# A change to a kernel

A Trainium2 kernel in raw Bass. Each change is traced through the code before it is run; then its result is given, and at the end why.

## The inputs

From the reference program:

~~~python
kernel_name = 'mk_adj_ffn_d4_adj_256_5ec9c3'
~~~

The reference program's inputs, by name, type and shape:

~~~text
x: float32 [1024, 256]
adj: int32 [1024, 1024]
L0_gnn_neigh: float32 [1024, 256]
L0_gnn_edge_emb: float32 [100000, 32]
L0_gnn_Wx1: float32 [256, 32]
L0_gnn_bx1: float32 [32]
L0_gnn_Wx2: float32 [32, 32]
L0_gnn_bx2: float32 [32]
L0_gnn_Wn1: float32 [256, 32]
L0_gnn_bn1: float32 [32]
L0_gnn_Wn2: float32 [32, 32]
L0_gnn_bn2: float32 [32]
L0_gnn_We: float32 [32, 32]
L0_gnn_be: float32 [32]
L0_gnn_Wv: float32 [256, 128]
L0_gnn_bv: float32 [128]
L0_gnn_Wfe: float32 [32, 128]
L0_gnn_bfe: float32 [128]
L0_gnn_Wfx: float32 [256, 128]
L0_gnn_bfx: float32 [128]
L0_ffn_gate_w: float32 [256, 16]
L0_ffn_gate_b: float32 [16]
L0_ffn_w1: float32 [16, 256, 512]
L0_ffn_b1: float32 [16, 512]
L0_ffn_w2: float32 [16, 512, 256]
L0_ffn_b2: float32 [16, 256]
L0_ffn_gamma: float32 [256]
L0_ffn_beta: float32 [256]
L1_gnn_W: float32 [256, 256]
L1_gnn_a_src: float32 [4, 64]
L1_gnn_a_dst: float32 [4, 64]
L1_ffn_gate_w: float32 [256, 8]
L1_ffn_gate_b: float32 [8]
L1_ffn_W1: float32 [8, 256, 512]
L1_ffn_b1: float32 [8, 512]
L1_ffn_W2: float32 [8, 512, 256]
L1_ffn_b2: float32 [8, 256]
L2_gnn_w1: float32 [256, 256]
L2_gnn_w2: float32 [256, 256]
L2_gnn_w3: float32 [256, 256]
L2_gnn_bias: float32 [256]
L2_ffn_Wr: float32 [256, 8]
L2_ffn_W1s: float32 [256, 1024]
L2_ffn_b1s: float32 [1024]
L2_ffn_W2s: float32 [1024, 256]
L2_ffn_b2s: float32 [256]
L2_ffn_W1p: float32 [8, 256, 1024]
L2_ffn_b1p: float32 [8, 1024]
L2_ffn_W2p: float32 [8, 1024, 256]
L2_ffn_b2p: float32 [8, 256]
L3_gnn_W: float32 [256, 256]
L3_gnn_a: float32 [512, 1]
L3_gnn_wtrans: float32 [512, 256]
L3_ffn_gate_w: float32 [256, 16]
L3_ffn_gate_b: float32 [16]
L3_ffn_w1: float32 [16, 256, 512]
L3_ffn_w2: float32 [16, 256, 512]
L3_ffn_w3: float32 [16, 512, 256]
~~~

## The kernel

This version passes the check below. Parts that the changes do not touch are left out, as marked.

~~~python
import concourse.bass as bass
from concourse import mybir
from contextlib import ExitStack
P = 128
N = 1024
NT = N // P
D = 256
DC = D // P
EPS = 1e-5
MASKED = -1e30
UN_NARROW, UN_WIDE = 4, 2
HEAD = 2
def build(nc, A, out):
    F32, BF16, I32, U32 = mybir.dt.float32, mybir.dt.bfloat16, mybir.dt.int32, mybir.dt.uint32
    F32R = mybir.dt.float32r
    ALU, ACT, AX = mybir.AluOpType, mybir.ActivationFunctionType, mybir.AxisListType
    def max_tiles(experts):
        return (2 * N + experts * (P - 1)) // P
    def loop_tiles(experts, un):
        return -(-max_tiles(experts) // un) * un
    SLOTS = max(loop_tiles(16, UN_NARROW), loop_tiles(8, UN_WIDE)) * P
    xn_rows = nc.dram_tensor("xn_rows", [N, D], F32, kind="Internal").ap()
    OWN = 2 * N
    y_rows = nc.dram_tensor("y_rows", [OWN + SLOTS, D], F32, kind="Internal").ap()
    top = ExitStack()
    with top:
        def keep(name, shape, dt=F32):
            return top.enter_context(nc.sbuf_tensor(name, shape, dt))
        x = keep("x", [P, NT, D])
        xn = keep("xn", [P, NT, D + 1])
        xnT = keep("xnT", [P, DC, N])
        neg = keep("neg", [P, NT, N])
# ... lines 33 to 42 stand in the diff
        power = keep("power", [P, NT, 1])
        wts = keep("wts", [P, 2, NT])
        etab = keep("etab", [1, 32], I32)
        more = keep("more", [1, 1], I32)
        table = keep("table", [P, 32 + UN_NARROW], U32)
        dest = keep("dest", [P, 32], U32)
# ... lines 49 to 55 stand in the diff
        sems = []
        class Phase:
            def __init__(self, name, side="left"):
                self.name, self.side, self.ctx = name, side, ExitStack()
            def __enter__(self):
                return self
            def sb(self, name, shape, dt=F32):
                return self.ctx.enter_context(nc.sbuf_tensor(f"{self.name}_{name}", shape, dt, side=self.side))
# ... lines 64 to 74 left out
            def link(ins):
                count[0] += 1
                ins.then_inc(sem, 1)
                eng.wait_ge(sem, count[0])
            return link
        def bc(ap, shape):
            return ap.to_broadcast(shape)
# ... lines 82 to 88 left out
        def norm_vector(dve, link, var_ready, rstd_ready, xn_ready):
# ... lines 90 to 96 left out
            for t in range(NT):
                nc.vector.tensor_scalar(xn[:, t, 0:D], x[:, t, :], mean_var[:, t, 0:1], rstd[:, t, :],
                                        ALU.subtract, ALU.mult).then_inc(xn_ready, 1)
        def rouse(ps, count):
            for n in range(count):
                nc.tensor.matmul(ps, ones_b[:, :], ones_b[:, :], start=True, stop=True)
        def norm_tensor(pe, tps, xn_ready, tp_ready, xnT_ready, idle=0):
            rouse(tps[1][:, 0, :], idle)
# ... lines 105 to 116 left out
        class RowNorm:
# ... lines 118 to 133 left out
            def norm(self, dve, t):
                dve.wait_ge(self.rstd_ready, t + 1)
                nc.vector.tensor_scalar(xn[:, t, 0:D], x[:, t, :], mean_var[:, t, 0:1], rstd[:, t, :],
                                        ALU.subtract, ALU.mult).then_inc(self.xn_ready, 1)
            def turn(self, pe, t):
                n = len(self.tp)
                pe.wait_ge(self.xn_ready, t + 1)
                if t >= n:
                    pe.wait_ge(self.xnT_ready, t - n + 1)
                for c in range(DC):
                    ins = nc.tensor.transpose(self.tp[t % n][:, c, :], xn[:, t, c * P:(c + 1) * P], ident[:, :])
                ins.then_inc(self.turned, 1)
            def place(self, act, t):
# ... lines 147 to 149 left out
        class Front(RowNorm):
# ... lines 151 to 159 left out
            def load(self, sp):
                sp.dma_start(self.gw[:, :, :], A[self.gw_name].rearrange("(c p) n -> p c n", p=P)).then_inc(self.loaded, 16)
                if self.gb_name:
                    sp.dma_start(self.gb[:, :], A[self.gb_name].unsqueeze(0).to_broadcast([P, self.E]))\
# ... lines 164 to 191 left out
        class WeightedSum:
            def __init__(self, ph, room):
                K = 2
                self.K = K
                self.yg = [room[t % len(room)][:, t // len(room) * K * D:(t // len(room) + 1) * K * D]
# ... lines 197 to 199 left out
            def load(self, sp):
                y_v = y_rows[0:self.K * N, :].rearrange("(k t p) d -> p t k d", p=P, t=NT)
                for t in range(NT):
                    sp.dma_start(self.yg[t], y_v[:, t, :, :]).then_inc(self.loaded[t], 16)
            def add(self, dve, link, t, acc, base):
                dve.wait_ge(self.loaded[t], 16)
                link(nc.vector.scalar_tensor_tensor(out=acc, in0=self.yg[t][:, 0, :], scalar=wts[:, 0, t:t + 1],
                                                    in1=base, op0=ALU.mult, op1=ALU.add))
                nc.vector.scalar_tensor_tensor(out=acc, in0=self.yg[t][:, 1, :], scalar=wts[:, 1, t:t + 1],
                                               in1=acc, op0=ALU.mult, op1=ALU.add).then_inc(self.ready, 1)
        class LastLayer:
            base = x
# ... lines 212 to 236 left out
        class Handover:
            base = x
            def vector_early(self, dve):
                pass
            def attach(self, ph, sums, pT, pY, pH):
                self.sums, self.linked = sums, ph.sem("sums_linked")
                self.spare = pY[0][:, 0:P]
                self.norm = RowNorm(ph, [q[:, :, :] for q in pT])
            def rows(self, dve, link):
# ... lines 246 to 255 left out
        def constants_gpsimd(pool, iota_i, iota_pi, made):
            link = linker(pool, made)
            link(nc.gpsimd.iota(iota_pi[:, :], pattern=[[1, 1]], base=0, channel_multiplier=1))
            link(nc.gpsimd.iota(iota_i[:, :], pattern=[[1, P]], base=0, channel_multiplier=0))
            link(nc.gpsimd.memset(ident[:, :], 0.0))
            link(nc.gpsimd.affine_select(out=ident[:, :], in_=ident[:, :], compare_op=ALU.not_equal, fill=1.0,
                                         base=0, pattern=[[-1, P]], channel_multiplier=1))
            link(nc.gpsimd.memset(before_b[:, :], 1.0))
            link(nc.gpsimd.affine_select(out=before_b[:, :], in_=before_b[:, :], compare_op=ALU.is_gt, fill=0.0,
                                         base=0, pattern=[[1, P]], channel_multiplier=-1))
        def constants_vector(dve, link, iota_i, iota_pi, lane_i, turn_i, made, roused):
            nc.vector.memset(ones_b[:, :], 1.0).then_inc(roused, 1)
            nc.vector.memset(table[:, :], 0)
            nc.vector.memset(power[:, :, :], -0.5).then_inc(roused, 1)
            nc.vector.memset(xn[:, :, D:D + 1], 1.0)
            dve.wait_ge(made, 2)
            nc.vector.tensor_copy(iota_p[:, :], iota_pi[:, :])
            for un in (UN_NARROW, UN_WIDE):
                nc.vector.tensor_scalar(lane_i[un][:, :], iota_i[:, 0:32], un - 1, None, ALU.bitwise_and)
# ... lines 275 to 293 stand in the diff
            g = [ph.sb(f"g{n}", [P, N]) for n in range(4)]
            t2 = [ph.sb(f"t2{n}", [P, N]) for n in range(4)]
            lm = [ph.sb(f"lm{n}", [P, N]) for n in range(2)]
            pT = [ph.sb(f"pT{n}", [P, NT, P]) for n in range(2)]
            small = ph.sb("small", [P, 4, units])
# ... lines 299 to 310 left out
            def _(dve):
                link = linker(dve, vec_done)
                def mask(u):
# ... lines 314 to 318 left out
                    nc.vector.tensor_tensor_reduce(
                        out=g[u % 4][:, :], in0=rows(u), in1=neg[:, u // heads, :], scale=1.0, scalar=-3e38,
# ... lines 321 to 346 left out
            def _(pool):
                link = linker(pool, pool_done)
                for u in range(units):
                    c = slice(u, u + 1)
                    pool.wait_ge(maxed, u + 1)
                    link(nc.gpsimd.tensor_scalar(bent[:, c], gm[:, c], -slope, rest[:, c], ALU.mult, ALU.add))
                    link(nc.gpsimd.tensor_scalar(b1[:, c], gm[:, c], -1.0, bent[:, c], ALU.mult,
                                                 ALU.max if lowest(u) else ALU.min))
                    nc.gpsimd.tensor_tensor(b2[:, c], b1[:, c], rest[:, c], ALU.subtract).then_inc(biased, 1)
# ... lines 356 to 391 left out
            def _(pe):
                if "tensor" in extra:
                    extra["tensor"](pe)
                def turn(u):
                    pe.wait_ge(shifted, u + 1)
                    for hf in range(2):
                        if u >= deep:
                            pe.wait_ge(exped, 2 * (u - deep) + hf + 1)
                        for c in range(hf * NT // 2, (hf + 1) * NT // 2):
                            ins = nc.tensor.transpose(tp[u % deep][:, c, :], lm[u % 2][:, c * P:(c + 1) * P],
                                                      ident[:, :])
                        ins.then_inc(turned, 1)
                def weigh(u):
                    k, part = divmod(u, group)
                    if k >= 2 and part == 0:
                        pe.wait_ge(finished, k - 1)
                    for c in range(NT):
                        if c % (NT // 2) == 0:
                            pe.wait_ge(exped, 2 * u + c // (NT // 2) + 1)
                        ins = nc.tensor.matmul(o[k % 2][:, part, 0:width], pT[u % 2][:, c, :], values(u, c),
# ... lines 412 to 428 left out
        def attend(block, ph, front, heads, slope, lowest, rows, rest, values, width, finish, scores, done, free=0,
                   settle=None, more=(), group=1):
# ... lines 431 to 512 left out
        def graph0(gate_of):
            HID, OUT, ED = 32, 128, 32
            with Phase("g0") as ph:
# ... lines 516 to 521 left out
                with Phase("p0") as pp:
# ... lines 523 to 665 left out
                    def _(dve):
# ... lines 667 to 679 left out
                        nc.vector.tensor_copy(wer[:, :, :], bc(we[:, :].unsqueeze(1), [HID, 2, HID])).then_inc(repeated, 1)
# ... lines 681 to 729 left out
        class BeforeGraph1(Handover):
            H, DH, SLOPE = 4, 64, 0.2
            base = xn
            def __init__(self, ph):
                H, DH = self.H, self.DH
# ... lines 735 to 745 left out
                self.columns, self.valued = ph.sem("columns"), ph.sem("valued")
# ... lines 747 to 758 left out
            def prefetch(self, sp):
# ... lines 760 to 762 left out
                for dst, name in ((self.gamma, "L0_ffn_gamma"), (self.beta, "L0_ffn_beta")):
                    sp.dma_start(dst[:, :], A[name].unsqueeze(0).to_broadcast([P, D])).then_inc(self.post_loaded, 16)
# ... lines 765 to 795 left out
            def project(self, pe, t):
                H = self.H
# ... lines 798 to 805 left out
                ins.then_inc(self.columns, 1)
# ... lines 807 to 814 left out
            def scalar(self, act):
                H, DH, SLOPE = self.H, self.DH, self.SLOPE
                nc.scalar.activation(spent[:, :], power[:, 0, :], ACT.Exp)
                def keep(t):
                    act.wait_ge(self.columns, t + 1)
                    nc.scalar.activation(self.dst[:, :, t * P:(t + 1) * P], self.pd[t % 2][:, :, :], ACT.Copy)\
                        .then_inc(self.columns_kept, 1)
                    act.wait_ge(self.valued, t + 1)
                    nc.scalar.activation(self.rest[:, t, :], self.pv[t % 2][:, D:D + H], ACT.Copy, scale=1.0 - SLOPE)
                    nc.scalar.activation(self.V[:, t, :, 0:DH], self.pv[t % 2][:, 0:D].rearrange("p (h d) -> p h d", h=H),
                                         ACT.Copy).then_inc(self.values_kept, 1)
# ... lines 826 to 830 left out
            def vector_early(self, dve):
                H, DH = self.H, self.DH
# ... lines 833 to 835 left out
                for k in range(2):
                    part = slice(k * DH, (k + 1) * DH)
# ... lines 838 to 841 left out
            def vector(self, dve):
# ... lines 843 to 846 left out
                nc.vector.tensor_copy(self.wab[:, :, :, :], bc(self.pw[:, :, :, 1:2], [P, DC, H, P])).then_inc(self.spread, 1)
# ... lines 848 to 855 left out
                def raised(t):
# ... lines 857 to 860 left out
                    nc.vector.scalar_tensor_tensor(out=x[:, t, :], in0=z, scalar=self.p_rstd[:, t:t + 1], in1=x[:, t, :],
                                                   op0=ALU.mult, op1=ALU.add).then_inc(self.x_ready, 1)
# ... lines 863 to 874 left out
        def graph1(before, gate_of):
            H, DH, SLOPE = before.H, before.DH, before.SLOPE
            rest, dst, V = before.rest, before.dst, before.V
            with Phase("g1") as ph:
                r, part = ph.sb("r", [P, NT, H, 1]), [ph.sb(f"part{n}", [P, H, DH]) for n in range(2)]
# ... lines 880 to 891 left out
        def graph2(gate_of, own_weights):
            KINDS = 3
            with Phase("g2") as ph:
# ... lines 895 to 904 left out
                loaded, vd, mm, split = ph.sem("loaded"), ph.sem("vd"), ph.sem("mm"), ph.sem("split")
# ... lines 906 to 915 left out
                def _(sp):
# ... lines 917 to 919 left out
                    sp.dma_start(bias[:, :], A["L2_gnn_bias"].unsqueeze(0).to_broadcast([P, D])).then_inc(loaded, 16)
# ... lines 921 to 931 left out
                def _(pe):
                    norm_tensor(pe, tps, xn_ready, tp_ready, xnT_ready, 56)
                    pe.wait_ge(loaded, 16 * (KINDS + 1))
                    for t in range(NT):
# ... lines 936 to 942 left out
                        ins.then_inc(mm, 1)
# ... lines 944 to 978 left out
                def _(dve):
# ... lines 980 to 984 left out
                    def take(t):
                        dve.wait_ge(mm, t + 1)
                        if t >= 2:
                            dve.wait_ge(rounded, t - 1)
                        nc.vector.tensor_scalar(first12[t % 2][:, :, :].bitcast(I32),
                                                psh[t % 2][:, 0:KINDS, :].bitcast(I32),
                                                -(1 << 12), None, ALU.bitwise_and).then_inc(cut, 1)
                        dve.wait_ge(cut, t + 1)
                        nc.vector.tensor_tensor(low[:, t, :, :], psh[t % 2][:, 0:KINDS, :], first12[t % 2][:, :, :],
                                                ALU.subtract).then_inc(split, 1)
# ... lines 995 to 1021 left out
        class BeforeGraph3(Handover):
            EARLY = NT // 2
            def __init__(self, ph, room):
                self.V = room
                self.projected, self.placed = ph.sem("projected"), ph.sem("placed")
# ... lines 1027 to 1035 left out
                self.columns, self.owns, self.kept = ph.sem("columns"), ph.sem("owns"), ph.sem("dst_kept")
# ... lines 1037 to 1050 left out
            def tensor(self, pe):
# ... lines 1052 to 1060 left out
                for t in range(NT + 1):
                    if t < NT:
                        self.norm.turn(pe, t)
                    if t >= 1:
# ... lines 1065 to 1069 left out
                        if t % (NT // 2) == 0:
                            ins.then_inc(self.columns, 1)
# ... lines 1072 to 1078 left out
                        if t - 1 < self.EARLY:
                            if t >= 3:
                                pe.wait_ge(self.placed, t - 2)
# ... lines 1082 to 1089 left out
            def scalar(self, act):
                nc.scalar.activation(spent[:, :], power[:, 0, :], ACT.Exp)
                for t in range(NT + 1):
                    if t < NT:
                        self.norm.place(act, t)
                    if t == NT // 2 + 1:
                        self.keep(act, 0)
                    if t == NT:
                        self.keep(act, 1)
                    if 1 <= t <= self.EARLY:
                        act.wait_ge(self.projected, t)
                        self.keep_values(self.pv[(t - 1) % 2].rearrange("p (k d) -> p k d", k=2), t - 1).then_inc(self.placed, 1)
# ... lines 1102 to 1104 left out
            def keep(self, act, hf):
                act.wait_ge(self.columns, hf + 1)
                ps, q = self.half(hf)
                nc.scalar.activation(self.dst[:, 0, q], ps, ACT.Copy).then_inc(self.kept, 1)
            def vector(self, dve):
# ... lines 1110 to 1115 left out
                nc.vector.tensor_copy(self.wab[:, :, :], bc(self.wa[:, :, 1:2], [P, DC, P])).then_inc(self.spread, 1)
                nc.vector.memset(self.V[:, :, 0, D:D + 1], 1.0)
                nc.vector.memset(self.V[:, :, 1, D:D + 1], -1.0)
                self.rows(dve, link)
                for hf in range(2):
                    dve.wait_ge(self.kept, hf + 1)
                    q = slice(hf * 512, (hf + 1) * 512)
                    nc.vector.tensor_scalar(self.dst[:, 1, q], self.dst[:, 0, q], -1.0, None, ALU.mult)
                dve.wait_ge(self.owns, 1)
                for sign in range(2):
                    nc.vector.tensor_scalar(self.rest[:, :, sign], self.pq, (SLOPE - 1.0) if sign else (1.0 - SLOPE),
                                            None, ALU.mult)
        def graph3(before, gate_of):
            SLOPE = 0.2
            rest, dst, V = before.rest, before.dst, before.V
            with Phase("g3") as ph:
# ... lines 1132 to 1141 left out
                def place(act):
# ... lines 1143 to 1149 left out
                def finish(u, dve, link, o, gm):
                    t, sign = divmod(u, 2)
                    link(nc.vector.reciprocal(r[:, u:u + 1], o[:, 0, D:D + 1]))
                    if not sign:
                        return nc.vector.tensor_scalar(up[:, t % 2, :], o[:, 0, 0:D], r[:, u:u + 1], None, ALU.mult)
                    return nc.vector.scalar_tensor_tensor(out=z[:, t % 2, :], in0=o[:, 0, 0:D], scalar=r[:, u:u + 1],
                                                          in1=up[:, t % 2, :], op0=ALU.mult, op1=ALU.add)
# ... lines 1157 to 1176 left out
                attend(block, ph, front, 2, SLOPE, lambda u: u % 2 == 1, lambda u: dst[:, u % 2, :],
# ... lines 1178 to 1180 left out
                       more={"tensor": project, "scalar_early": place, "scalar_step": scalar_step,
                             "scalar_end": lambda act: exp_step(NT - 1, act), "vector_step": vector_step,
                             "vector_end": lambda dve, link: elu(NT - 1, dve, link)})
        def gate(ph, L, E, all_probs, un, function, spare, room, dense):
            UN = un
# ... lines 1186 to 1221 stand in the diff
            on_tiles, weighted = ph.sem("on_tiles"), ph.sem("weighted")
# ... lines 1223 to 1234 stand in the diff
                pe.wait_ge(weighted, 1)
                pe.wait_ge(on_slots, 1)
                for q in range(2 * NT):
                    ins = nc.tensor.matmul(pst[:, :, :], on_slot[:, q, :], token[:, q, :, :],
# ... lines 1239 to 1245 stand in the diff
                nc.scalar.activation(den[:, 0, :], den[:, 0, :], ACT.Exp).then_inc(exped, 1)
            def scalar_column(act):
                act.wait_ge(on_tiles, 1)
                nc.scalar.activation(token[:, :, 1, :], on_tile[:, :, :], ACT.Copy, scale=iota_p[:, :]).then_inc(weighted, 1)
                nc.scalar.activation(spent[:, :], power[:, 0, :], function)
            def pool_part(pool):
                pool.wait_ge(slots_known, 1)
                for q in range(POOL_SLOTS):
                    ins = nc.gpsimd.tensor_scalar(on_slot[:, q, :], iota_row[:, :], slot_f[:, q:q + 1], None, ALU.is_equal)
                ins.then_inc(on_slots, 1)
            links = []
# ... lines 1257 to 1336 stand in the diff
                else:
                    link(nc.vector.tensor_scalar(den[:, 1, :], den[:, 0, :], 1.0, None, ALU.add))
                link(nc.vector.reciprocal(wts[:, 0, :], den[:, 1, :]))
# ... lines 1340 to 1352 stand in the diff
                self.E, self.name, self.pT = E, name, pT
                self.rows, self.turned_rows = ph.sb("dense", [P, NT, E]), ph.sb("denseT", [E, N])
                self.b2 = ph.sb("b2", [E, D])
                self.ready, self.turned, self.kept = ph.sem("dense_ready"), ph.sem("dense_turned"), ph.sem("dense_kept")
                self.loaded, self.summed, self.added = ph.sem("b2_loaded"), ph.sem("bias_summed"), ph.sem("bias_added")
            def load(self, sp):
                sp.dma_start(self.b2[:, :], A[self.name][0:self.E, :]).then_inc(self.loaded, 16)
            def turn(self, pe):
                pe.wait_ge(self.ready, 1)
                for t in range(NT):
                    n, part = divmod(t, DC)
                    if n >= 2 and part == 0:
                        pe.wait_ge(self.kept, n - 1)
                    ins = nc.tensor.transpose(self.pT[n % 2][0:self.E, part, :], self.rows[:, t, :], ident[:, :])
                    if part == DC - 1:
                        ins.then_inc(self.turned, 1)
                pe.wait_ge(self.kept, NT // DC)
            def keep(self, act):
                for n in range(NT // DC):
                    act.wait_ge(self.turned, n + 1)
                    nc.scalar.activation(self.turned_rows[:, n * DC * P:(n + 1) * DC * P].rearrange("e (c q) -> e c q", c=DC),
                                         self.pT[n % 2][0:self.E, :, :], ACT.Copy).then_inc(self.kept, 1)
# ... lines 1375 to 1387 left out
        class OwnTiles:
# ... lines 1389 to 1435 left out
            def split_weights(self, dve):
                dve.wait_ge(self.w_rounded, 1)
                nc.vector.tensor_tensor(self.w2_lo[:, :], w2_own[:, :], self.w2_hi[:, :].bitcast(F32), ALU.subtract)\
                    .then_inc(self.w_split, 1)
            def split_hidden(self, dve, k):
                m = k % 2
                dve.wait_ge(self.rounded, k + 1)
                nc.vector.tensor_tensor(self.h_lo[m][:, :, :], self.hT[m], self.h_hi[m][:, :, :].bitcast(F32), ALU.subtract)\
# ... lines 1444 to 1450 left out
        def experts(L, E, F, kind, all_probs, own_loaded, w1_name, w2_name, b2_name, after):
            UN = un = UN_WIDE if own_loaded else UN_NARROW
            T = loop_tiles(E, UN)
            FC = F // P
# ... lines 1455 to 1457 left out
            LEAST = 2 * N // P // UN
            LAG = UN + (2 if own_loaded else 1)
            with Phase(f"r{L}") as pr, Phase(f"e{L}") as ph:
# ... lines 1461 to 1463 left out
                room = [h[:, :, :].rearrange("p f q -> p (f q)") for h in (pT if own_loaded else pH)]
                biases = SecondBiases(pr, E, b2_name, pT) if b2_name else None
                gate_tensor, gate_scalar, gate_vector, gate_pool, tiles_known, rows_known = \
                    gate(pr, L, E, all_probs, un, function, None if own_loaded else pY[1][:, 0:P], room, biases)
# ... lines 1468 to 1471 left out
                idx = [ph.sb(f"idx{n}", [P, 1], U32) for n in range(UN)]
                to = [ph.sb(f"to{n}", [P, 1], U32) for n in range(UN)]
# ... lines 1474 to 1495 left out
                def loop(eng, step):
                    eng.wait_ge(tiles_known, 1)
                    further = eng.value_load(more[0:1, 0:1], min_val=LEAST - HEAD, max_val=T // UN - HEAD)
                    for i in range(HEAD):
                        for b in range(UN):
                            step(i, b)
                    with eng.Fori(HEAD, T // UN) as i:
                        with eng.If(i < further + HEAD):
                            for b in range(UN):
                                step(i, b)
                    return further + (HEAD - 1)
                own = OwnTiles(ph, FC, function, pH, pY, hT, h_hi, h_lo, w2_hi[1], w2_lo[1], ys, own_loaded) if own_loaded else None
# ... lines 1508 to 1512 left out
                def _(sp):
# ... lines 1514 to 1518 left out
                    if biases:
                        biases.load(sp)
                    after.prefetch(sp)
                    def step(i, b):
# ... lines 1523 to 1540 left out
                    loop(sp, step)
# ... lines 1542 to 1545 left out
                def _(pool):
# ... lines 1547 to 1562 left out
                    def step(i, b):
# ... lines 1564 to 1567 left out
                    last = loop(pool, step)
# ... lines 1569 to 1574 left out
                def _(pe):
                    def turn(i, b):
                        t = UN * i + b
                        pe.wait_ge(xs_loaded[b], 16 * (i + 1))
                        if not early(i, b, 2):
                            pe.wait_ge(xsT_ready, t - 1)
                        for c in range(DC):
                            ins = nc.tensor.transpose(pT[b % 2][:, c, :], xs[b][:, c * P:(c + 1) * P], ident[:, :])
                        ins.then_inc(turned, 1)
# ... lines 1584 to 1595 left out
                    def fall(i, b):
# ... lines 1597 to 1599 left out
                        if own and early(i, b, UN):
                            pe.wait_ge(own.kept, NT - 1 + b)
# ... lines 1602 to 1609 left out
                    def step(i, b):
                        turn(i, b)
                        if own and early(i, b, UN):
                            own.clear(pe, b)
                        if not early(i, b, 1):
                            rise(*before(i, b, 1))
                        if own and early(i, b, 2) and b == 1:
                            own.fall(pe, NT - 1)
# ... lines 1618 to 1620 left out
                    if own:
                        for k in range(NT):
                            own.rise(pe, k)
                            if k == 0:
                                ranks(pe)
                            if k > 0:
                                own.fall(pe, k - 1)
                            if k == 4:
                                table_of_pairs(pe)
# ... lines 1630 to 1642 stand in the diff
                def _(act):
                    def step(i, b):
                        t = UN * i + b
                        act.wait_ge(w2_loaded[b], 16 * (i + 2))
                        if own and early(i, b, UN):
                            act.wait_ge(own.fallen, NT - 1 + b)
                            act.wait_ge(own.split, NT - 1 + b)
# ... lines 1650 to 1670 left out
                    if own:
                        own.round_weights(act)
                        for k in range(NT):
                            own.activate(act, k)
                            if k == 2:
# ... lines 1676 to 1684 stand in the diff
                    def copy(i, b):
                        t = UN * i + b
                        dve.wait_ge(turned, t + 1)
                        if not early(i, b, 2):
                            dve.wait_ge(h_summed, t - 1)
                        nc.vector.tensor_copy(xsT[b % 2][:, :, :], pT[b % 2][:, :, :]).then_inc(xsT_ready, 1)
                        next_rows(b, t + UN)
                    def next_rows(b, r):
                        nc.vector.tensor_copy(idx[b][:, :], table[:, bass.ds(r, 1)]).then_inc(idx_ready, 1)
                    def product(i, b):
# ... lines 1695 to 1698 left out
                        nc.vector.tensor_tensor(hT[b % 2], sg[b % 2][:, :, :], pH[b % 2][:, FC:2 * FC, :],
                                                ALU.mult).then_inc(h_ready, 1)
                    def split_w2(i, b):
                        dve.wait_ge(w2_rounded, UN * i + b + 1)
                        nc.vector.tensor_tensor(w2_lo[b % 2][:, :], w2[b][:, :], w2_hi[b % 2][:, :].bitcast(F32),
                                                ALU.subtract).then_inc(w2_split, 1)
                    def split_h(i, b):
                        dve.wait_ge(h_rounded, UN * i + b + 1)
                        nc.vector.tensor_tensor(h_lo[b % 2][:, :, :], hT[b % 2], h_hi[b % 2][:, :, :].bitcast(F32),
                                                ALU.subtract).then_inc(h_split, 1)
                    def end(i, b):
# ... lines 1710 to 1713 left out
                        nc.vector.tensor_copy(to[b][:, :], dest[:, bass.ds(t, 1)])
                        nc.vector.tensor_copy(ys[b][:, :], pY[b % 2][:, :]).then_inc(y_ready, 1)
                    def step(i, b):
# ... lines 1717 to 1722 left out
                        if own and early(i, b, 2) and b == 1:
                            own.end(dve, NT - 1)
                        if not early(i, b, 2):
                            end(*before(i, b, 2))
                    def first_rows(dve):
# ... lines 1728 to 1745 stand in the diff
                    split_w2(last, UN - 1)
                    if kind == "silu":
                        product(last, UN - 1)
                    split_h(last, UN - 1)
                    end(last, UN - 2)
                    end(last, UN - 1)
                    if biases:
                        biases.add(dve, after.base)
                    after.vector(dve)
        def ffn(L, E, F, kind, after, b2=True, all_probs=False, own_loaded=None):
# ... lines 1756 to 1768 left out
        with Phase("own", "right") as po:
# ... lines 1770 to 1772 left out
            own_weights = [(w1_own[:, :], A["w1_2"][8, :, :]), (w2_own[:, :], A["w2_2"][8, :, :]),
                           (b2_own[:, :], A["b2_2"][8, :].unsqueeze(0).to_broadcast([P, D]))]
# ... lines 1775 to 1782 left out
def _arrays(inputs):
# ... lines 1784 to 1786 left out
    def rows(w):
# ... lines 1788 to 1802 left out
    out["w1_0"] = np.concatenate([rows(a("L0_ffn_w1")), cols(a("L0_ffn_b1"))], 2)
    out["w2_0"], out["b2_0"] = rows(a("L0_ffn_w2")), a("L0_ffn_b2")
    out["w1_1"] = np.concatenate([rows(a("L1_ffn_W1")), cols(a("L1_ffn_b1"))], 2)
    out["w2_1"], out["b2_1"] = rows(a("L1_ffn_W2")), a("L1_ffn_b2")
    w1 = np.concatenate([a("L2_ffn_W1p"), a("L2_ffn_W1s")[None]])
    w2 = np.concatenate([a("L2_ffn_W2p"), a("L2_ffn_W2s")[None]])
    out["w1_2"] = np.concatenate([rows(w1), cols(np.concatenate([a("L2_ffn_b1p"), a("L2_ffn_b1s")[None]]))], 2)
    out["w2_2"], out["b2_2"] = rows(w2), np.concatenate([a("L2_ffn_b2p"), a("L2_ffn_b2s")[None]])
    out["w1_3"] = np.concatenate([rows(a("L3_ffn_w1")), rows(a("L3_ffn_w2"))], 2)
    out["w2_3"] = rows(a("L3_ffn_w3"))
    return {n: np.ascontiguousarray(v) for n, v in out.items()}
def kernel(**inputs):
# ... lines 1815 to 1821 left out
    out = nc.dram_tensor("out", [N, D], mybir.dt.float32, kind="ExternalOutput").ap()
# ... lines 1823 to 1825 left out
~~~

## The check

Each version is built for the chip and then run in the instruction-level simulator with its race detector on. The run must end, and the outputs must be finite and agree with the reference within bounds. A version can fail by a data race, a semaphore race, a deadlock, NaN or inf, wrong values, a read of memory that it has not written, or a refusal by the build. The simulator fills memory that was never written with NaN and refuses most reads of bytes that still belong to an earlier tile. The race detector takes semaphore waits and drains, with what follows from them, as order. Queue order serves between TensorE's matmuls and transposes, except in the row-tile case below; on another engine it does not order a compute instruction's write after an earlier compute instruction's read, whatever the distance. It also counts as data races, when nothing orders them, two engines on one PSUM bank and 32-partition quadrant, reads included; two matmuls from different row tiles of one tiling mode into one bank and quadrant; and two Pool instructions in which different Q7 cores both read or both write the same 16 partitions, the cores being counted from each operand's start partition. A wait on an engine's compute instruction covers its earlier compute instructions. Most reads of SBUF or PSUM bytes last written under another tensor's name are refused, padding included.

## Change 1, to the kernel above

~~~diff
--- before.py
+++ after.py
@@ -33,10 +33,12 @@
         ident = keep("ident", [P, P])
         ones_b = keep("ones_b", [P, P], BF16)
         before_b = keep("before_b", [P, P], BF16)
-        iota_128 = keep("iota_128", [P, NT])
-        iota_uns, lane_rows, turn_rows, part_rows = ({un: keep(f"{name}{un}", [P, 32]) for un in (UN_NARROW, UN_WIDE)}
-                                                     for name in ("iota_un", "lane_row", "turn_row", "part_row"))
-        before_e = keep("before_e", [P, 16, 16])
+        iota_uns, lane_rows, turn_rows = ({un: keep(f"{name}{un}", [P, 32]) for un in (UN_NARROW, UN_WIDE)}
+                                          for name in ("iota_un", "lane_row", "turn_row"))
+        part_rows = {un: keep(f"part_row{un}", [P, 32], BF16) for un in (UN_NARROW, UN_WIDE)}
+        iota_b = keep("iota_b", [P, P], BF16)
+        CODE = NT
+        code_row = keep("code_row", [P, 2 * NT, 32], BF16)
         stats = keep("stats", [P, NT, 6])
         mean_var = keep("mean_var", [P, NT, 2])
         rstd = keep("rstd", [P, NT, 1])
@@ -49,7 +51,6 @@
         own = keep("own", [P, 32])
         iota_row = keep("iota_row", [P, P])
         iota_p, spent = keep("iota_p", [P, 1]), keep("spent", [P, 1])
-        token_row, side_row = keep("token_row", [P, 2, NT]), keep("side_row", [P, 2, NT])
         lg = keep("lg", [P, NT, 16])
         v8 = keep("v8", [P, NT, 8])
         i8 = keep("i8", [P, NT, 8], U32)
@@ -275,19 +276,16 @@
                 nc.vector.tensor_scalar(turn_i[un][:, :], iota_i[:, 0:32], un.bit_length() - 1, None,
                                         ALU.logical_shift_right)
             link(nc.vector.tensor_copy(iota_row[:, :], iota_i[:, :]))
-            for k in range(2):
-                nc.vector.tensor_scalar(token_row[:, k, :], iota_row[:, 0:NT], float(P), None, ALU.mult)
-                nc.vector.memset(side_row[:, k, :], float((k + 1) * N))
-            link(nc.vector.tensor_scalar(own[:, :], iota_row[:, 0:32], float(P), float(OWN), ALU.mult, ALU.add))
+            nc.vector.tensor_copy(iota_b[:, :], iota_row[:, :])
+            nc.vector.tensor_scalar(code_row[:, :, :], bc(iota_row[:, 0:2 * NT].unsqueeze(2), [P, 2 * NT, 32]),
+                                    float(CODE), None, ALU.add)
+            link(nc.vector.tensor_scalar(own[:, :], iota_row[:, 0:32], float(P), float(OWN + CODE * P), ALU.mult, ALU.add))
             nc.vector.tensor_scalar(own[:, :], own[:, :], iota_p[:, :], None, ALU.add)
-            nc.vector.tensor_scalar(iota_128[:, :], iota_row[:, 0:NT], float(P), None, ALU.mult)
             for un in (UN_NARROW, UN_WIDE):
                 nc.vector.tensor_copy(lane_rows[un][:, :], lane_i[un][:, :])
                 nc.vector.tensor_copy(turn_rows[un][:, :], turn_i[un][:, :])
                 nc.vector.tensor_scalar(part_rows[un][:, :], iota_row[:, 0:32], 1.0 / un, None, ALU.mult)
                 nc.vector.tensor_scalar(iota_uns[un][:, :], iota_row[:, 0:32], float(un), None, ALU.mult)
-            nc.vector.tensor_tensor(before_e[:, :, :], bc(iota_row[:, 0:16].unsqueeze(1), [P, 16, 16]),
-                                    bc(iota_row[:, 0:16].unsqueeze(2), [P, 16, 16]), ALU.is_lt)
         def attention(block, ph, heads, slope, lowest, rows, rest, values, width, finish,
                       scores=None, extra=(), group=1):
             units = NT * heads
@@ -1186,36 +1184,33 @@
             iota_un, lane_row, turn_row, part_row = iota_uns[UN], lane_rows[UN], turn_rows[UN], part_rows[UN]
             R = loop_tiles(E, UN)
             ez = ph.sb("ez", [P, NT, E])
-            oh = ph.sb("oh", [P, 2, NT, E])
-            both = ph.sb("both", [P, NT, E], BF16)
-            over = ph.sb("over", [P, E, NT])
-            tiles = ph.sb("tiles", [P, E])
-            prev = ph.sb("prev", [P, E, E])
+            oh = ph.sb("oh", [P, 2, NT, E], BF16)
+            both = ph.sb("both", [P, NT + 1, E], BF16)
+            filled, tiles = ph.sb("filled", [P, E], U32), ph.sb("tiles", [P, E], U32)
             base = ph.sb("base", [P, E])
             upto = ph.sb("upto", [P, E])
-            nth, start = ph.sb("nth", [P, 2, NT, E]), ph.sb("start", [P, 2, NT, E])
+            place_in = ph.sb("place_in", [P, NT, E])
+            nth = ph.sb("nth", [P, 2, NT, E])
             pos = ph.sb("pos", [P, 2, NT], U32)
-            posf = ph.sb("posf", [P, 2, NT])
-            startf = ph.sb("startf", [P, 2, NT])
-            slot_i, tile_i = ph.sb("slot_i", [P, 2 * NT], U32), ph.sb("tile_i", [P, 2 * NT], U32)
+            slot_i, tile_i = ph.sb("slot_i", [P, 2 * NT], U32), ph.sb("tile_i", [P, 2 * NT, 1], U32)
             slot_f = ph.sb("slot_f", [P, 2 * NT])
-            POOL_SLOTS = 6
-            tile_f = ph.sb("tile_f", [P, 2 * NT, 1])
+            POOL_SLOTS = 4
             on_slot = ph.sb("on_slot", [P, 2 * NT, P], BF16)
-            on_tile = ph.sb("on_tile", [P, 2 * NT, R])
-            token = ph.sb("token", [P, 2 * NT, 3, R], BF16)
-            side, row_f, none = (ph.sb(n, [P, R]) for n in ("side", "row_f", "none"))
+            on_tile = ph.sb("on_tile", [P, 2 * NT, R], BF16)
+            token = ph.sb("token", [P, 2 * NT, 2, R], BF16)
+            row = ph.sb("row", [P, R], U32)
+            none = ph.sb("none", [P, R])
             past = ph.sb("past", [1, R, E])
             et = ph.sb("et", [1, R])
             used = ph.sb("used", [P, R // UN])
             turns = ph.sb("turns", [P, 1])
             edges, above = ph.sb("edges", [P, UN - 1]), ph.sb("above", [P, 2 * NT, UN - 1])
             lane, back = ph.sb("lane", [P, 2 * NT, 1]), ph.sb("back", [P, 1])
-            place, packed = ph.sb("place", [P, 2 * NT, 1]), ph.sb("packed", [1, R])
+            place, packed = ph.sb("place", [P, 2 * NT, 1], BF16), ph.sb("packed", [1, R])
             den = ph.sb("den", [P, 3, NT])
-            psr = room[0][:, 0:NT * E].rearrange("p (t e) -> p t e", e=E)
-            psc = room[1][:, 0:E]
-            pst = room[1][:, E:E + 3 * R].rearrange("p (k r) -> p k r", r=R)
+            psr = room[0][:, 0:(NT + 1) * E].rearrange("p (t e) -> p t e", e=E)
+            psc = psr[:, NT, :]
+            pst = room[1][:, 0:2 * R].rearrange("p (k r) -> p k r", r=R)
             vd, mm, exped = ph.sem("vd"), ph.sem("mm"), ph.sem("exped")
             onehot, placed, centred = ph.sem("onehot"), ph.sem("placed"), ph.sem("centred")
             slots_known, on_slots = ph.sem("slots_known"), ph.sem("on_slots")
@@ -1223,12 +1218,10 @@
             tiles_known, rows_known = ph.sem("tiles_known"), ph.sem("rows_known")
             def tensor_ranks(pe):
                 pe.wait_ge(onehot, 1)
-                for t in range(NT):
-                    for q in range(t + 1):
-                        nc.tensor.matmul(psr[:, t, :], (before_b if q == t else ones_b)[:, :], both[:, q, :],
-                                         start=(q == 0), stop=(q == t))
-                for q in range(NT):
-                    ins = nc.tensor.matmul(psc[:, :], ones_b[:, :], both[:, q, :], start=(q == 0), stop=(q == NT - 1))
+                nc.tensor.matmul(psr, before_b[:, :], both[:, :, :], start=True, stop=False)
+                for behind in range(1, NT + 1):
+                    ins = nc.tensor.matmul(psr[:, behind:, :], ones_b[:, :], both[:, 0:NT + 1 - behind, :],
+                                           start=False, stop=(behind == NT))
                 ins.then_inc(mm, 1)
             def tensor_table(pe):
                 pe.wait_ge(placed, 1)
@@ -1239,7 +1232,7 @@
                                            start=(q == 0), stop=(q == 2 * NT - 1))
                 ins.then_inc(mm, 1)
                 if spare is not None:
-                    rouse(spare, 72)
+                    rouse(spare, 56)
             def scalar_exps(act):
                 act.wait_ge(centred, 1)
                 nc.scalar.activation(ez[:, :, :], ez[:, :, :], ACT.Exp)
@@ -1257,80 +1250,74 @@
             def vector_onehots(dve):
                 links.append(linker(dve, vd))
                 link = links[0]
+                nc.vector.memset(both[:, NT, :], 0.0)
                 for k in range(2):
                     ins = nc.vector.tensor_tensor(oh[:, k, :, :], bc(iota_row[:, 0:E].unsqueeze(1), [P, NT, E]),
                                                   bc(i8[:, :, k:k + 1], [P, NT, E]), ALU.is_equal)
                 link(ins)
-                nc.vector.tensor_tensor(both[:, :, :], oh[:, 0, :, :], oh[:, 1, :, :], ALU.add).then_inc(onehot, 1)
+                nc.vector.tensor_tensor(both[:, 0:NT, :], oh[:, 0, :, :], oh[:, 1, :, :], ALU.add).then_inc(onehot, 1)
                 nc.vector.tensor_tensor(ez[:, :, :], lg[:, :, 0:E], bc(v8[:, :, 0:1], [P, NT, E]), ALU.subtract)
                 nc.vector.tensor_tensor(den[:, 0, :], v8[:, :, 1], v8[:, :, 0], ALU.subtract).then_inc(centred, 1)
             def vector_slots(dve):
                 link = links[0]
                 dve.wait_ge(mm, 1)
+                link(nc.vector.tensor_scalar(filled[:, :], psc, float(P - 1), None, ALU.add))
+                link(nc.vector.tensor_scalar(tiles[:, :], filled[:, :], P.bit_length() - 1, None, ALU.logical_shift_right))
+                link(nc.vector.tensor_tensor_scan(upto[:, :], tiles[:, :], bc(iota_row[:, 0:1], [P, E]), 0.0, ALU.add, ALU.max))
+                nc.vector.tensor_scalar(used[:, :], iota_un[:, 0:R // UN], upto[:, E - 1:E], None, ALU.is_lt)
+                link(nc.vector.tensor_tensor(base[:, :], upto[:, :], tiles[:, :], ALU.subtract))
+                nc.vector.tensor_reduce(turns[:, :], used[:, :], AX.X, ALU.add)
+                link(nc.vector.scalar_tensor_tensor(out=place_in[:, :, :], in0=bc(base[:, :].unsqueeze(1), [P, NT, E]),
+                                                    scalar=float(P), in1=psr[:, 0:NT, :], op0=ALU.mult, op1=ALU.add))
+                nc.vector.tensor_scalar(back[:, :], turns[:, :], -1.0, 1.0 / UN, ALU.mult, ALU.add)
+                nc.vector.tensor_scalar(edges[:, :], iota_row[:, 1:UN], turns[:, :], None, ALU.mult)
                 for k in range(2):
-                    ins = nc.vector.tensor_tensor(nth[:, k, :, :], oh[:, k, :, :], psr[:, :, :], ALU.mult)
+                    ins = nc.vector.tensor_tensor(nth[:, k, :, :], oh[:, k, :, :], place_in[:, :, :], ALU.mult)
                 link(ins)
-                link(nc.vector.tensor_reduce(posf[:, :, :], nth[:, :, :, :], AX.X, ALU.add))
-                link(nc.vector.tensor_copy(pos[:, :, :], posf[:, :, :]))
+                with nc.allow_low_precision(reason="whole numbers under 4096"):
+                    link(nc.vector.tensor_reduce(pos[:, :, :], nth[:, :, :, :], AX.X, ALU.add))
                 pairs = pos[:, :, :].rearrange("p k t -> p (k t)")
-                link(nc.vector.tensor_scalar(slot_i[:, :], pairs, P - 1, None, ALU.bitwise_and))
+                nc.vector.tensor_scalar(slot_i[:, :], pairs, P - 1, None, ALU.bitwise_and)
+                link(nc.vector.tensor_scalar(tile_i[:, :, 0], pairs, P.bit_length() - 1, None, ALU.logical_shift_right))
                 nc.vector.tensor_copy(slot_f[:, :], slot_i[:, :]).then_inc(slots_known, 1)
-                nc.vector.tensor_scalar(tile_i[:, :], pairs, P.bit_length() - 1, None, ALU.logical_shift_right)
             def vector_tiles(dve):
                 link = links[0]
-                link(nc.vector.tensor_tensor(over[:, :, :], bc(psc.unsqueeze(2), [P, E, NT]),
-                                             bc(iota_128[:, :].unsqueeze(1), [P, E, NT]), ALU.is_gt))
-                link(nc.vector.tensor_reduce(tiles[:, :], over[:, :, :], AX.X, ALU.add))
-                link(nc.vector.tensor_tensor_scan(upto[:, :], tiles[:, :], bc(iota_un[:, 0:1], [P, E]), 0.0, ALU.add, ALU.max))
-                link(nc.vector.tensor_tensor(base[:, :], upto[:, :], tiles[:, :], ALU.subtract))
-                for k in range(2):
-                    ins = nc.vector.tensor_tensor(start[:, k, :, :], oh[:, k, :, :], bc(base[:, :].unsqueeze(1), [P, NT, E]),
-                                                  ALU.mult)
-                link(ins)
-                nc.vector.tensor_scalar(used[:, :], iota_un[:, 0:R // UN], upto[:, E - 1:E], None, ALU.is_lt)
-                link(nc.vector.tensor_reduce(startf[:, :, :], start[:, :, :, :], AX.X, ALU.add))
-                nc.vector.tensor_tensor(tile_f[:, :, 0], startf[:, :, :].rearrange("p k t -> p (k t)"), tile_i[:, :], ALU.add)
-                link(nc.vector.tensor_reduce(turns[:, :], used[:, :], AX.X, ALU.add))
-                nc.vector.tensor_scalar(back[:, :], turns[:, :], -1.0, 1.0 / UN, ALU.mult, ALU.add)
-                link(nc.vector.tensor_scalar(edges[:, :], iota_row[:, 1:UN], turns[:, :], None, ALU.mult))
-                link(nc.vector.tensor_tensor(above[:, :, :], bc(tile_f[:, :, :], [P, 2 * NT, UN - 1]),
+                link(nc.vector.tensor_tensor(above[:, :, :], bc(tile_i[:, :, :], [P, 2 * NT, UN - 1]),
                                              bc(edges[:, :].unsqueeze(1), [P, 2 * NT, UN - 1]), ALU.is_ge))
                 link(nc.vector.tensor_reduce(lane[:, :, 0], above[:, :, :], AX.X, ALU.add))
                 link(nc.vector.scalar_tensor_tensor(out=place[:, :, 0], in0=lane[:, :, 0], scalar=back[:, :],
-                                                    in1=tile_f[:, :, 0], op0=ALU.mult, op1=ALU.add))
+                                                    in1=tile_i[:, :, 0], op0=ALU.mult, op1=ALU.add))
             def vector_columns(dve):
                 link = links[0]
                 nc.vector.tensor_tensor(on_tile[:, :, :], bc(part_row[:, 0:R].unsqueeze(1), [P, 2 * NT, R]),
                                         bc(place[:, :, :], [P, 2 * NT, R]), ALU.is_equal).then_inc(on_tiles, 1)
                 dve.wait_ge(on_tiles, 1)
-                for row, n in ((token_row, 0), (side_row, 2)):
-                    nc.vector.tensor_tensor(token[:, :, n, :], on_tile[:, :, :],
-                                                  bc(row[:, :, :].rearrange("p k t -> p (k t)").unsqueeze(2), [P, 2 * NT, R]),
-                                                  ALU.mult)
-                nc.vector.tensor_tensor(on_slot[:, POOL_SLOTS:, :], bc(iota_row[:, :].unsqueeze(1), [P, 2 * NT - POOL_SLOTS, P]),
-                                        bc(slot_f[:, POOL_SLOTS:].unsqueeze(2), [P, 2 * NT - POOL_SLOTS, P]), ALU.is_equal)\
-                    .then_inc(placed, 1)
+                nc.vector.tensor_tensor(token[:, :, 0, :], on_tile[:, :, :], code_row[:, :, 0:R], ALU.mult)
+                for q in range(POOL_SLOTS, 2 * NT):
+                    ins = nc.vector.tensor_scalar(on_slot[:, q, :], iota_b[:, :], slot_f[:, q:q + 1], None, ALU.is_equal)
+                ins.then_inc(placed, 1)
                 link(nc.vector.scalar_tensor_tensor(out=packed[:, :], in0=lane_row[0:1, 0:R], scalar=turns[0:1, :],
                                                     in1=turn_row[0:1, 0:R], op0=ALU.mult, op1=ALU.add))
                 link(nc.vector.tensor_tensor(past[:, :, :], bc(upto[0:1, :].unsqueeze(1), [1, R, E]),
                                              bc(packed[:, :].unsqueeze(2), [1, R, E]), ALU.is_le))
+            def vector_rows(dve):
+                link = links[0]
+                dve.wait_ge(mm, 2)
+                link(nc.vector.tensor_copy(none[:, :], pst[:, 1, :]))
+                link(nc.vector.scalar_tensor_tensor(out=row[:, :], in0=pst[:, 0, :], scalar=float(P), in1=none[:, :],
+                                                    op0=ALU.mult, op1=ALU.add))
+                nc.vector.tensor_scalar(table[:, 0:R], row[:, :], N - 1, None, ALU.bitwise_and).then_inc(rows_known, 1)
+            def vector_experts(dve):
+                link = links[0]
                 link(nc.vector.tensor_reduce(et[:, :], past[:, :, :], AX.X, ALU.add))
                 nc.vector.tensor_scalar(etab[0:1, 0:R], et[:, :], float(E - 1), None, ALU.min)
                 nc.vector.tensor_scalar(more[:, :], turns[0:1, :], float(-HEAD), None, ALU.add).then_inc(tiles_known, 1)
-            def vector_rows(dve):
-                link = links[0]
-                dve.wait_ge(mm, 2)
-                nc.vector.tensor_copy(side[:, :], pst[:, 2, :])
-                nc.vector.tensor_copy(row_f[:, :], pst[:, 1, :])
-                link(nc.vector.tensor_copy(none[:, :], pst[:, 0, :]))
-                nc.vector.tensor_tensor(table[:, 0:R], none[:, :], row_f[:, :], ALU.add).then_inc(rows_known, 1)
             def vector_dest(dve):
                 link = linker(dve, ph.sem("dest_linked"))
-                nc.vector.tensor_scalar(row_f[:, :], side[:, :], -float(N), 0.0, ALU.add, ALU.max)
-                link(nc.vector.scalar_tensor_tensor(out=none[:, :], in0=side[:, :], scalar=0.0, in1=own[:, 0:R],
+                link(nc.vector.scalar_tensor_tensor(out=none[:, :], in0=row[:, :], scalar=0.0, in1=own[:, 0:R],
                                                     op0=ALU.is_equal, op1=ALU.mult))
-                link(nc.vector.tensor_tensor(row_f[:, :], row_f[:, :], none[:, :], ALU.add))
-                nc.vector.tensor_tensor(dest[:, 0:R], row_f[:, :], table[:, 0:R], ALU.add)
+                nc.vector.scalar_tensor_tensor(out=dest[:, 0:R], in0=row[:, :], scalar=-float(CODE * P), in1=none[:, :],
+                                               op0=ALU.add, op1=ALU.add)
                 dve.wait_ge(exped, 1)
                 if all_probs:
                     link(nc.vector.tensor_reduce(den[:, 1, :], ez[:, :, :], AX.X, ALU.add))
@@ -1340,13 +1327,13 @@
                 link(nc.vector.tensor_tensor(wts[:, 1, :], den[:, 0, :], wts[:, 0, :], ALU.mult))
                 if dense:
                     for k in range(2):
-                        ins = nc.vector.tensor_tensor(oh[:, k, :, :], oh[:, k, :, :], bc(wts[:, k, :].unsqueeze(2), [P, NT, E]),
+                        ins = nc.vector.tensor_tensor(nth[:, k, :, :], oh[:, k, :, :], bc(wts[:, k, :].unsqueeze(2), [P, NT, E]),
                                                       ALU.mult)
                     link(ins)
-                    nc.vector.tensor_tensor(dense.rows[:, :, :], oh[:, 0, :, :], oh[:, 1, :, :], ALU.add)\
+                    nc.vector.tensor_tensor(dense.rows[:, :, :], nth[:, 0, :, :], nth[:, 1, :, :], ALU.add)\
                         .then_inc(dense.ready, 1)
             return ((tensor_ranks, tensor_table), (scalar_exps, scalar_column),
-                    (vector_onehots, vector_slots, vector_tiles, vector_columns, vector_rows, vector_dest),
+                    (vector_onehots, vector_slots, vector_tiles, vector_columns, vector_rows, vector_experts, vector_dest),
                     pool_part, tiles_known, rows_known)
         class SecondBiases:
             def __init__(self, ph, E, name, pT):
@@ -1630,13 +1617,12 @@
                     else:
                         ranks(pe)
                         table_of_pairs(pe)
-                    if biases:
-                        biases.turn(pe)
                     last = loop(pe, step)
                     rise(last, UN - 1)
                     fall(last, UN - 2)
                     fall(last, UN - 1)
                     if biases:
+                        biases.turn(pe)
                         biases.sum(pe)
                     after.tensor(pe)
                 @block.scalar
@@ -1676,9 +1662,9 @@
                                 column(act)
                     else:
                         column(act)
+                    loop(act, step)
                     if biases:
                         biases.keep(act)
-                    loop(act, step)
                     after.scalar(act)
                 @block.vector
                 def _(dve):
@@ -1728,18 +1714,18 @@
                         dve.wait_ge(rows_known, 1)
                         for b in range(UN):
                             next_rows(b, b)
-                    onehots, slots, tiles, columns, rows, destinations = gate_vector
+                    onehots, slots, tiles, columns, rows, experts_known, destinations = gate_vector
                     onehots(dve)
                     if own:
                         for k in range(NT):
-                            for part in {0: [slots, own.split_weights], 1: [tiles], 2: [columns],
+                            for part in {0: [slots, own.split_weights], 1: [tiles], 2: [columns, experts_known],
                                          5: [rows, first_rows, destinations]}.get(k, []):
                                 part(dve)
                             own.split_hidden(dve, k)
                             if k > 0:
                                 own.end(dve, k - 1)
                     else:
-                        for part in (slots, tiles, columns, rows, first_rows, destinations):
+                        for part in (slots, tiles, columns, rows, first_rows, experts_known, destinations):
                             part(dve)
                     after.vector_early(dve)
                     last = loop(dve, step)
~~~

### Trace

1. Hunks in order.
- Constants: `iota_128`, `before_e`, `token_row` and `side_row` go. `part_rows` becomes BF16, and `iota_b` [P,128] BF16 and `code_row` [P,16,32] BF16 arrive with `CODE = 8`.
- Constant values: `own` gains `CODE*P`.
- Gate buffers: `oh`, `both` (9 planes), `on_tile` and `place` are BF16. `filled`, `tiles`, `tile_i` and `row` are U32, and `token` has two planes. `psc` moves into `psr`, `pst` takes `room[1][:, 0:2R]`, and `POOL_SLOTS` is 4.
- `tensor_ranks`: 9 wide matmuls. `tensor_table`: 56 spare matmuls.
- Vector parts: positions include the tile base, there is one coded row, and `vector_experts` is split off.
- `biases.turn` and `biases.keep` move after the loops.

2. Do the wide matmuls give the ranks? The first, `matmul(psr, before_b, both[:, :, :], start=True, stop=False)`, writes all 9 planes. For behind=1, planes 1..8 gain ones·both[0..7]. For behind=4, planes 4..8 gain both[0..4]. For behind=8, plane 8 gains both[0]. Plane t therefore holds before·both[t] plus ones·both[0..t-1], and plane 8 holds 0 plus all of both[0..7], which is the count. Width is at most 9·16 = 144 fp32, 576 bytes, inside one bank. Only one `start` hits the bank, so no bits are cleared mid-group. The Trainium skill's PSUM page says a matmul without `first_mm` adds where the bit is set, and the first set them all.

3. Plane 0 never sees `stop=True`. Does its read suffer? The same page says `last_mm` behaves as 0x0 and that the hardware allows a synchronised read mid-group. `dve.wait_ge(mm, 1)` is met by the ninth matmul, so the read is synchronised.

4. Is plane 8 of `both` written? `nc.vector.memset(both[:, NT, :], 0.0)` precedes the instruction with `.then_inc(onehot, 1)` on Vector. PE waits `onehot` 1, and a wait covers the earlier ones.

5. `vector_slots`, count 300: `filled` = 427, shifted by 7 = 3 tiles; count 0 gives 127>>7 = 0; count 128 gives 255>>7 = 1. `upto` scans with `iota_row[:, 0:1]` = 0. `used` is unlinked, but the link on `base` covers it before `turns` reads it. `turns` is unlinked, but the link on `place_in` covers it before `back` and `edges`. Both of those are covered by the link on `nth`.

6. `place_in` takes `in0` from SBUF and `in1` from PSUM, one PSUM input, which is legal. PE's next write to that bank: with own, `turn` into pT[0], or without it, `rise` into pH. Both come after `pe.wait_ge(placed, 1)`, which follows the linked `place_in`.

7. Position: base 5, rank 130 gives 770; 770&127 = 2 and 770>>7 = 6 = 5+1, as the old sum gave. The reduction writes U32, which a low-precision check could refuse. It stands inside `with nc.allow_low_precision(...)`, the one-hot leaves one non-zero term, and the values stay under 4096. `slot_i` is unlinked, yet the link on `tile_i` covers it before `slot_f`.

8. Does BF16 `place` stay exact? For UN=4 and 16 experts, R = 32 (31 rounded up), so values are quarters below 8. For UN=2 and 8 experts, R = 24, so they are halves below 12. Both fit 8 significant bits. `part_row` up to 31/2 = 15.5 also fits. The is_equal match is therefore exact. U32 against F32 in `above` is a mix already present in the one-hot comparison with `i8`.

9. Columns: `code_row` runs 8..23, exact in BF16. `scalar_column` writes plane 1 = on_tile·iota_p, at most 127, and DVE writes plane 0, so bytes are disjoint. `placed` sits on the last `on_slot` row, q=15; Pool writes 0..3 and Vector 4..15, again disjoint. PE waits `placed`, `weighted` and `on_slots`. `iota_b` is BF16 with 0..127, and the pointer scalar `slot_f` is F32. Each has a writer: `iota_b` and `code_row` are written after the linked `iota_row`, and the following link on `own` covers them.

10. Decode: pair k=1, t=3, p=5 has code 8+11 = 19, so row = 2432+5 = 2437. `table` = 2437&1023 = 389 = 3·128+5. `dest` = 2437−1024 = 1413 = 1024+389, side 1. An empty slot has row 0, table 0, and `none` = own = 2048+1024+128r+p, so dest = 2048+128r+p. For k=0 the row starts at 1024, never 0, so the empty test cannot catch a real pair. `none` is read by the linked `row` before `vector_dest` overwrites it.

11. `vector_experts`: `past` is linked in columns, `et` is linked, and `tiles_known` is on `more`, covering `etab`. Can postponing it block anything? Without own, it follows `first_rows`, which waits only `rows_known`, incremented by Vector itself after `mm` 2. PE runs ranks and table before `loop`, Scalar its column, so neither needs `tiles_known` first. The Pool and SP preambles are partly left out.

12. Dense: `nth` is overwritten by products with `wts`. Its last reader, the `pos` reduction, was linked, so the write after read is ordered. `link(ins)` precedes the sum into `dense.rows`.

13. `biases.turn` after the loop: which reads of pT are open? The last are Vector's `copy`, ending in `xsT_ready`. `rise(last, UN - 1)` consumes xsT of the last tile; its wait line is left out, but a passing rise must be ordered after that copy, and copies are in order. Scalar reaches `keep` after its loop, whose inputs come from PE work issued before `turn`, including the last `rise`. For n=2, PE waits `kept` 1, and Scalar supplies it after `turned` 1. The closing `pe.wait_ge(self.kept, NT // DC)` = 4 is met by four keeps, and `sum` follows it. Vector reaches `biases.add` after `end(last, UN - 1)`, fed by falls issued before `turn`. No cycle appears.

14. Removed waits: the old `turn` also kept pT from the loop by `kept`; with the turn gone from before it, PE's first transposes need only psr and pst to be read. Step 6 covers psr. pst is read by the linked `none` and `row` instructions before `rows_known`, `idx_ready` and so `xs_loaded`.

15. Weighing: ranks, decode, rounding and links all hold. The riskiest new access is the unordered-looking reuse of pT by `biases.turn` after the loop, closed by `rise(last, UN - 1)` before it and `pe.wait_ge(self.kept, NT // DC)` after it. What remains is builder behaviour on mixed dtypes and unseen uses of removed names. The forecast is that the version passes.

Verdict before the run: it passes the check (chance of passing: 84 in 100).

### Result

The version passed the check. It also gave the right result on a Trainium2 chip.

## Why change 1 passed

A near version failed with a data race:

~~~text
RaceCondition: Single-core race (core 0)
READ(r2_past) without proper synchronization with prior op WRITE(r2_past) which is DVE instruction #1015, but this READ is only synchronized with DVE instructions through #1014.
Prior Instruction I-9865 : DVE TensorTensor wait:S[r2_vd]>=13 out=[dt.float32@r2_past_set:[[192, 1], [1, 192]]] in=[dt.float32@r2_upto_set:[[8, 1], [0, 24], [1, 8]], dt.float32@r2_packed_set:[[24, 1], [1, 24], [0, 8]]] op=AluOpType.is_le 
Current Instruction I-9866 : DVE TensorReduce out=[dt.float32@r2_et_set:[[24, 1], [1, 24]]] in=[dt.float32@r2_past_set:[[192, 1], [8, 24], [1, 8]]] op=AluOpType.add axis=AxisListType.X  update:S[r2_vd]++1
~~~

From that version to this one:

~~~diff
--- before.py
+++ after.py
@@ -1299,6 +1299,6 @@
                 link(nc.vector.scalar_tensor_tensor(out=packed[:, :], in0=lane_row[0:1, 0:R], scalar=turns[0:1, :],
                                                     in1=turn_row[0:1, 0:R], op0=ALU.mult, op1=ALU.add))
-                nc.vector.tensor_tensor(past[:, :, :], bc(upto[0:1, :].unsqueeze(1), [1, R, E]),
-                                        bc(packed[:, :].unsqueeze(2), [1, R, E]), ALU.is_le)
+                link(nc.vector.tensor_tensor(past[:, :, :], bc(upto[0:1, :].unsqueeze(1), [1, R, E]),
+                                             bc(packed[:, :].unsqueeze(2), [1, R, E]), ALU.is_le))
             def vector_rows(dve):
                 link = links[0]
~~~

The change cuts the expert-table code in two. `past` is still written at the end of `vector_columns`, but its reader, the `et` reduction, now opens `vector_experts`. For a layer with own tiles the order is `2: [columns, experts_known]`, so these two Vector instructions are still neighbours. Only the `link(` around the `past` comparison makes the engine wait for the write before the read.

The near version drops exactly that `link(`. Its message names the pair: instruction #1015 writes `r2_past`, and the next instruction, I-9866, reads it while synchronised only through #1014. The operand has 24 × 8 = 192 elements, the 24 tiles and 8 experts of that layer.

The deciding rule, that queue order on Vector does not make a read after a write safe, comes from the message. The Trainium skill's VectorE page agrees: the pipeline drain does not protect a same-engine read-after-write, and stale reads were measured on trn2. In the kernel before the change the same comparison was linked too.

In layers without own tiles, `rows` and `first_rows` run between writer and reader. The later links inside `rows` would likely cover the write there even without its own link.

The trace in hindsight. The forecast was right. Step 11 decided it: it says `past` is linked in columns before `et` reads it, which is the line the near version lacks. It does not mention that the two instructions are adjacent in the own-tiles order, and step 15 ranks the reuse of `pT` as riskier. Recounted: 9 × 16 × 4 = 576 bytes; 427 >> 7 = 3; 19 × 128 + 5 = 2437; 2437 − 1024 = 1413. Steps 6, 13 and 14 rest partly on left-out lines of `rise`, Scalar's step and Pool's gather. The pass settles for the simulator the `pT` reuse, the mixed U32, BF16 and F32 operands and the removed names; the chip gave the right result as well.

To carry over. When a chain of linked Vector instructions is split into parts that are scheduled separately, check in every order in which the parts run that the last write of one part is waited for before the first read of the next, above all where the parts end up adjacent.
